# A change to a kernel

A Trainium2 kernel in raw Bass. Each change is traced through the code before it is run; then its result is given, and at the end why.

## The inputs

From the reference program:

~~~python
kernel_name = 'mk_xattn_ffn_d1_seqx_r8_776fa1'
_drawn_inputs = setup_inputs
def setup_inputs(seed: int=0):
    np.random.seed(seed)
    _w = jnp.asarray
    def _rec_inputs():
        import jax
        import jax.numpy as jnp
        _rk = jax.random.key(seed)
        x = 7.22e-05 + 1 * jax.random.normal(jax.random.fold_in(_rk, 1), (16, 128, 256), jnp.float32)
        _lenS = 128 - jax.random.randint(jax.random.fold_in(_rk, 7), (16,), 0, max(1, 128 // 4) + 1, jnp.int32)
        _lenS2 = 128 - jax.random.randint(jax.random.fold_in(_rk, 8), (16,), 0, max(1, 128 // 4) + 1, jnp.int32)
        _ctx_512P = jax.random.normal(jax.random.fold_in(_rk, 11), (16, 16, 64), jnp.float32)
        _ctx_512c = jax.random.dirichlet(jax.random.fold_in(_rk, 511), 0.3 * jnp.ones((16,), jnp.float32), (16, 128))
        _ctx_512t = jnp.einsum('bsk,bkd->bsd', _ctx_512c, _ctx_512P)
        _ctx_512t = _ctx_512t * jax.lax.rsqrt(jnp.mean(jnp.square(_ctx_512t)) + 1e-12) * 0.953939
        ctx_512 = -0.000514642 + 1.00011 * (_ctx_512t + 0.3 * jax.random.normal(jax.random.fold_in(_rk, 611), (16, 128, 64), jnp.float32))
        return (x, ctx_512)
    x, ctx_512 = _rec_inputs()
    def _L0_xattn_setup():
        import jax, jax.numpy as jnp
        import numpy as np
        import math
        NUM_Q_HEADS = 32
        NUM_KV_HEADS = 8
        key = jax.random.key(seed)
        k1, k2, k3 = jax.random.split(key, 3)
        B, S, E = (2, 256, 256)
        kv_E = NUM_KV_HEADS * (E // NUM_Q_HEADS)
        q = jax.random.normal(k1, (B, S, E), dtype=jnp.float32)
        k = jax.random.normal(k2, (B, S, kv_E), dtype=jnp.float32)
        v = jax.random.normal(k3, (B, S, kv_E), dtype=jnp.float32)
        return {'q': q, 'k': k, 'v': v}
    _L0_xattn_all = _L0_xattn_setup()
    _L0_xattn_in = {k: v for k, v in _L0_xattn_all.items() if k in ()}
    del _L0_xattn_all
    def _L0_ffn_setup():
        import jax, jax.numpy as jnp
        import numpy as np
        NUM_ACT = 2
        key = jax.random.key(seed)
        k1, k2, k3, k4, k5 = jax.random.split(key, 5)
        B, S, D, I, E = (4, 64, 256, 512, 8)
        x = jax.random.normal(k1, (B, S, D), dtype=jnp.float32)
        gate_w = jax.random.normal(k2, (E, D), dtype=jnp.float32) * 0.02
        w1 = jax.random.normal(k3, (E, I, D), dtype=jnp.float32) * 0.02
        w2 = jax.random.normal(k4, (E, D, I), dtype=jnp.float32) * 0.02
        w3 = jax.random.normal(k5, (E, I, D), dtype=jnp.float32) * 0.02
        return {'x': x, 'gate_w': gate_w, 'w1': w1, 'w2': w2, 'w3': w3}
    _L0_ffn_all = _L0_ffn_setup()
    _L0_ffn_in = {k: v for k, v in _L0_ffn_all.items() if k in ('gate_w', 'w1', 'w2', 'w3')}
    del _L0_ffn_all
    return {'x': x, 'ctx_512': ctx_512, 'L0_ffn_gate_w': _L0_ffn_in['gate_w'], 'L0_ffn_w1': _L0_ffn_in['w1'], 'L0_ffn_w2': _L0_ffn_in['w2'], 'L0_ffn_w3': _L0_ffn_in['w3']}
def setup_inputs(seed=0):
    import zlib
    import numpy as np
    out = dict(_drawn_inputs(seed))
    spreads = {}
    factors = {'L0_ffn_gate_w': 5.254, 'L0_ffn_w1': 4.615, 'L0_ffn_w2': 4.568, 'L0_ffn_w3': 4.567}
    for name, (base, spread) in spreads.items():
        noise = np.random.default_rng([zlib.crc32(name.encode()), seed]).standard_normal(out[name].shape)
        drawn = base * np.exp(spread * noise) if base else spread * noise
        out[name] = jnp.asarray(drawn.astype(out[name].dtype))
    for name, factor in factors.items():
        out[name] = (out[name] * factor).astype(out[name].dtype)
    return out
~~~

## The kernel

This version passes the check below. Parts that the changes do not touch are left out, as marked.

~~~python
from contextlib import ExitStack
import concourse.bass as bass
from concourse import mybir
from concourse.bass import IndirectOffsetOnAxis
ALU = mybir.AluOpType
ACT = mybir.ActivationFunctionType
AX = mybir.AxisListType
F32 = mybir.dt.float32
BF16 = mybir.dt.bfloat16
F32R = mybir.dt.float32r
I32 = mybir.dt.int32
U32 = mybir.dt.uint32
P = 128
B, D, KV, G, HD = 16, 256, 8, 4, 8
H = KV * G
T = B * P
E, F, TOPK = 8, 512, 2
KC, FC = D // P, F // P
EPS = 1e-5
SCALE = 1.0 / float(HD) ** 0.5
TERMS = [(0, 0), (1, 0), (2, 0), (0, 1), (1, 1), (0, 2)]
RUNS = [(0, 3), (24, 2), (40, 1)]
K_RUNS = [(0, 3), (3, 2), (5, 1)]
QK_ROWS = len(TERMS) * HD
NEG_ROW = P - 3
QUAD = 4
STRIP = P // QUAD
ROUNDS = KV // QUAD
HALF = STRIP // ROUNDS
KV_AT = [2 * (k % QUAD) + k // QUAD for k in range(KV)]
XR, KR, VR, QR = 8, 4, 3, 4
GROUPS = [(0, 1), (1, 4), (4, 8), (8, 12), (12, 16)]
UNITS = [(b, b + 2) for b in range(0, B - 2, 2)] + [(B - 2, B - 1), (B - 1, B)]
LAST = len(UNITS) - 1
def rows_gone(p):
    return sum(16 * TOPK * (hi - lo) for lo, hi in UNITS[p % 2:p + 1:2])
PAIR_OF_ONES = 1 + 0x3F80 / 2 ** 23
FILL = (1, 0, 1, 1, 1, 0, 1, 1)
REGION = T + P
RW = D + 2
SPLIT, EARLY = 512, 5
NT = (TOPK * T + E * (P - 1)) // P
RING = 4
C_ID, C_TRI, C_ONE, C_IOTA, C_BASE, C_TILE, C_END = 0, 128, 256, 384, 392, 400, 400 + NT
def constants():
    import numpy as np
    c = np.zeros((P, C_END), np.float32)
    p = np.arange(P)
    c[:, C_ID:C_ID + P] = np.eye(P)
    c[:, C_TRI:C_TRI + P] = p[:, None] < p[None, :]
    c[:, C_ONE:C_ONE + P] = 1.0
    c[:, C_IOTA:C_IOTA + E] = np.arange(E)
    c[:, C_BASE:C_BASE + E] = np.arange(E) * REGION
    c[:, C_TILE:C_TILE + NT] = np.arange(NT) * P
    i = (np.arange(B + 1)[None, :] * P + p[:, None]).astype(np.int32)
    return c, i
def build(nc, x, kT, v, gateT, w1T, w3T, w2T, cf, ci, out):
    kparts_d = nc.dram_tensor("kparts_d", (3, B * HD, KV * P), BF16, kind="Internal").ap()
    qparts_d = nc.dram_tensor("qparts_d", (B, KC, 3, P, P), BF16, kind="Internal").ap()
    slots_d = nc.dram_tensor("slots_d", (E * REGION + P, RW), F32, kind="Internal").ap()
    with ExitStack() as ctx:
        attention = ExitStack()
        def sb(name, shape, dt=F32):
            return ctx.enter_context(nc.sbuf_tensor(name, shape, dt))
        def sb1(name, shape, dt=F32):
            return attention.enter_context(nc.sbuf_tensor(name, shape, dt))
        def sem(name):
            return ctx.enter_context(nc.semaphore(name))
        def sems(name, n):
            return [sem(f"{name}{i}") for i in range(n)]
        w2 = sb("w2", [P, E * FC * D])
        gate = sb("gate", [P, KC, E])
        cst = sb("cst", [P, C_END])
        tok_id = sb("tok_id", [P, B + 1], I32)
        ident = cst[:, C_ID:C_ID + P]
        identb = sb("identb", [P, P], BF16)
        trib = sb("trib", [P, P], BF16)
        onesb = sb("onesb", [P, P], BF16)
        pad = sb("pad", [P, RW])
        cnti = sb("cnti", [P, 2, E], I32)
        ntl = sb("ntl", [P, E])
        cum = sb("cum", [P, E])
        ge = sb("ge", [P, NT, E])
        gn = sb("gn", [P, NT, E])
        te = sb("te", [P, NT])
        nx = sb("nx", [P, E])
        ta = sb("ta", [P, NT])
        row0 = sb("row0", [P, NT], I32)
        texp = sb("texp", [P, NT], I32)
        dst = sb("dst", [P, E], I32)
        w13 = sb1("w13", [P, 2, E * KC * F])
        early = sb1("early", [P, EARLY * SPLIT])
        qst_raw = sb1("qst", [P, QR * H * P // 2])
        prob = sb1("prob", [P, KV, G * P])
        qst = qst_raw[:, :].bitcast(BF16).rearrange("p (r h s) -> p r h s", r=QR, h=H)
        staging = prob[:, :, :].rearrange("p k n -> p (k n)")
# ... lines 97 to 146 left out
        bank = [ctx.enter_context(nc.psum_tensor(f"bank{i}", [P, 512], F32)) for i in range(8)]
# ... lines 148 to 181 left out
        R_LG, R_TOP, R_DLT, R_IDX, R_IDF, R_HOT = 1, 3, 4, 6, 7, 8
        ROOT0, ROOT = 11, 3
        W_PIECES = 8
        N_SPLIT = 2 * E * KC * F // SPLIT
        def split_column(m):
            return m // (N_SPLIT // 2), (m % (N_SPLIT // 2)) * SPLIT
        FIRST = RING + 1
        ROLLED = (NT - FIRST - 1) // RING
# ... lines 190 to 197 left out
        def known_below(j, n):
            return isinstance(j, int) and j < n
        def ring_count(j, r):
            return (j - r) * (16 // RING)
# ... lines 202 to 206 left out
        def held_x(b):
            return xin[:, b, :] if b < XR else xin2[:, b - XR, :]
# ... lines 209 to 211 left out
            def load_x(b):
                sp.dma_start(held_x(b), x[b * P:(b + 1) * P, :]).then_inc(in_x[b], 16)
# ... lines 214 to 220 left out
            def store_k(j):
                sp.wait_ge(k_split, (1, 3, 4)[j])
                sp.dma_start(kparts_d[j], kp[:, j, :]).then_inc(kparts_out, 16)
# ... lines 224 to 410 left out
        def _(pool):
# ... lines 412 to 440 left out
            def add_res(b):
                pool.wait_ge(y_step, 2 * b + 2)
                if b >= XR:
                    pool.wait_ge(in_res[b % 2], 16 * ((b - XR) // 2 + 1))
                if b >= 2:
                    pool.wait_ge(x2_out[b % 2], 16 * (b // 2))
                    pool.wait_ge(norm2, b - 1)
                pool.tensor_tensor(x2[:, b % 2, :], att[:, :], xin[:, b, :] if b < XR else xres[:, b % 2, :], ALU.add).then_inc(x2_ready, 1)
            def put_tokens(p):
                lo, hi = UNITS[p]
                if 2 <= p < LAST:
                    pool.wait_ge(rows_out[p % 2], rows_gone(p - 2))
                held = rows[:, lo % 4:lo % 4 + hi - lo, :, D:D + 1].rearrange("p u k o -> p u (k o)")
                pool.tensor_copy(held.bitcast(I32), tok_id[:, lo:hi, None].broadcast_to((P, hi - lo, TOPK)))\
                    .then_inc(tok_put, 1)
            def add_seen(p):
                pool.wait_ge(route, ROUTE * (p + 1))
                if p >= 1:
                    pool.wait_ge(rank_ready, p)
                lo, hi = UNITS[p]
                for b in range(lo, hi):
                    pool.wait_ge(seen_ready, b + 1)
                    pool.tensor_tensor(seen[:, (p + 1) % 2, :], seen[:, (p + (b > lo)) % 2, :], hotb[:, b - lo, :],
                                       ALU.add).then_inc(seen_ready, 1)
            def scatter(p, u):
                lo, hi = UNITS[p]
                if u == 0:
                    pool.wait_ge(pos_step, POS * (p + 1))
                    pool.wait_ge(row_copied[p % 3], 16 * (p // 3 + 1))
                    pool.wait_ge(w_step, 3 * (p + 1))
                    pool.wait_ge(tok_put, p + 1)
                for k in range(TOPK):
                    n = TOPK * u + k
                    pool.indirect_dma_start(
                        slots_d, IndirectOffsetOnAxis(ap=slot[:, p % 3, n:n + 1], axis=0),
                        rows[:, lo % 4 + u, k, :], None).then_inc(rows_out[p % 2], 16)
# ... lines 477 to 484 left out
            def root_rows(n):
                if n == 2:
                    pool.memset(mhalf[:, :], -0.5).then_inc(half, 1)
                    pool.wait_ge(half, 1)
                pool.wait_ge(guess1, n + 3)
                root(rs1, mv1, *GROUPS[n], n - 2, root1)
            def root_unit(p):
                pool.wait_ge(eps2, p + 1)
                root(rs2, mv2, *UNITS[p], p, root2)
# ... lines 494 to 499 left out
            def split_lo(n):
                w, c = split_column(n)
                pool.wait_ge(hi_done, n + 1)
                pool.tensor_tensor(wlo[:, w, c:c + SPLIT], w13[:, w, c:c + SPLIT],
                                   whi[:, w, c:c + SPLIT], ALU.subtract).then_inc(lo_pool, 1)
            clear_q(0, 0)
            clear_q(1, 0)
            q_residual2(0)
            clear_q(2, 1)
            q_residual2(1)
            clear_q(3, 2)
            q_residual2(2)
            root_rows(2)
            clear_small()
            for i in range(-2, B):
                if i % 2 == 1 and 0 <= i + 1 < B:
                    neg_split(i + 1, 3)
                if i % 2 == 0 and 0 <= i + 1 < B:
                    neg_split(i + 1, 3)
                if i == 4:
                    split_lo(1)
                if i % 2 == 1 and 0 <= i - 3 < B - 2:
                    root_unit((i - 3) // 2)
                if i % 2 == 1 and 0 <= i - 5 < B - 2:
                    scatter((i - 5) // 2, 0)
                if i == 6:
                    root_rows(4)
                if i == 6:
                    split_lo(2)
                if i % 2 == 1 and 0 <= i - 1 < B:
                    add_res(i - 1)
                if i % 2 == 1 and 0 <= i - 5 < B - 2:
                    scatter((i - 5) // 2, 1)
                if i % 2 == 0 and 0 <= i - 1 < B:
                    add_res(i - 1)
                if i % 2 == 0 and 3 <= i + 5 < B:
                    q_residual2(i + 5)
                if i % 2 == 0 and 0 <= i - 4 < B - 2:
                    add_seen((i - 4) // 2)
                if i % 2 == 1 and 0 <= i + 2 < B:
                    neg_split(i + 2, 0)
                if i == 7:
                    split_lo(4)
                if i % 2 == 0 and 0 <= i + 2 < B:
                    neg_split(i + 2, 0)
                if i % 2 == 0 and 0 <= i + 2 < B:
                    neg_split(i + 2, 1)
                if i % 2 == 1 and 0 <= i + 2 < B:
                    neg_split(i + 2, 1)
                if i % 2 == 1 and 3 <= i + 5 < B:
                    q_residual2(i + 5)
                if i % 2 == 0 and 0 <= i + 2 < B:
                    neg_split(i + 2, 2)
                if i % 2 == 1 and 0 <= i + 2 < B:
                    neg_split(i + 2, 2)
                if i % 2 == 1 and 0 <= i - 3 < B - 2:
                    put_tokens((i - 3) // 2)
                if i == 1:
                    root_rows(3)
            root_unit(7)
            add_res(15)
            root_unit(8)
            add_seen(6)
            put_tokens(7)
            scatter(6, 0)
            scatter(6, 1)
            put_tokens(8)
            add_seen(7)
            scatter(7, 0)
            scatter(8, 0)
            pool.wait_ge(pads_out, 16 * (E + 2))
            for u in range(2):
                pool.wait_ge(x2_out[u], 16 * B // 2)
            def add_out(j, r4):
                pool.wait_ge(y2_read, j + 1)
                pool.wait_ge(meta_done, j + 1)
                pool.indirect_dma_start(
                    out, IndirectOffsetOnAxis(ap=meta[:, r4, 0:1].bitcast(I32), axis=0),
                    ys[:, r4, :], None, compute_op=ALU.add).then_inc(added[r4], 16)
            for j in range(NT):
                if j >= 1:
                    pool.wait_ge(added[(j - 1) % RING], ring_count(j - 1, (j - 1) % RING) + 16)
                add_out(j, j % RING)
        @block.tensor
        def _(pe):
            pe.wait_ge(in_id, 16)
            def q_transpose(b, turned, negated, ranked):
                pe.wait_ge(norm1, b + 1)
                if turned >= 0:
                    pe.wait_ge(q_res, turned + 1)
                if negated >= 0:
                    pe.wait_ge(negT_read, negated + 1)
                if ranked >= 0:
                    pe.wait_ge(pos_step, POS * ranked + 1)
                for c in range(KC):
                    m = pe.transpose(ps_a[:, c * P:(c + 1) * P], xn1[:, b % 2, c * P:(c + 1) * P], ident)
                m.then_inc(qT_ready, 1)
            def score_group(n):
                b, g = n // KV, n % KV
                if g == 0:
                    pe.wait_ge(qst_in[b % QR], 16 * len(RUNS) * (b // QR + 1))
                    pe.wait_ge(kst_in[b % KR], 16 * (len(K_RUNS) * (b // KR + 1) + (3 if b % KR == 0 else 0)))
                if n >= 3:
                    pe.wait_ge(max_done, n - 2)
                for _ in range(FILL[g]):
                    pe.matmul(ps_s[n % 3][:, :], qst[0:NEG_ROW, b % QR, G * g, :], kst[0:NEG_ROW, b % KR, 0:G * P],
                              start=True, stop=True)
                for h in range(G * g, G * g + G):
                    m = pe.matmul(ps_s[n % 3][:, (h % G) * P:(h % G + 1) * P], qst[0:NEG_ROW, b % QR, h, :],
                                  kst[0:NEG_ROW, b % KR, g * P:(g + 1) * P], start=True, stop=True)
                m.then_inc(s_ready, 1)
            def neg_transpose(b, turned, negated, ranked):
                pe.wait_ge(neg_step, 4 * b + 4)
                if b == 0:
                    pe.wait_ge(cast_b, 2)
                if turned >= 0:
                    pe.wait_ge(q_res, turned + 1)
                if negated >= 0:
                    pe.wait_ge(negT_read, negated + 1)
                if ranked >= 0:
                    pe.wait_ge(pos_step, POS * ranked + 1)
                pe.transpose(ps_a[0:3 * H, 0:P // 2].bitcast(BF16), negp[:, b % 2].rearrange("p j h -> p (j h)"),
                             identb[:, :]).then_inc(negT_ready, 1)
            def e_products(b, k):
                if k == 0:
                    pe.wait_ge(neg_in[b % QR], 16 * (b // QR + 1))
# ... lines 626 to 628 left out
                pe.matmul(ps_e[k % 2][:, :], kst[:, b % KR, kv * P:(kv + 1) * P],
                          qst[:, b % QR, kv * G:(kv + 1) * G, :].rearrange("p h s -> p (h s)"),
                          start=True, stop=True).then_inc(e_ready, 1)
            def pv(b, r):
                if r == 0:
                    pe.wait_ge(in_v[b % VR], 16 * (b // VR + 1))
                    if b >= 1:
                        pe.wait_ge(oT_read, b)
                pe.wait_ge(exp_done, KV * b + (r + 1) * QUAD)
                for j in range(QUAD):
                    k = r * QUAD + j
                    m = pe.matmul(ps_o[j * STRIP:(j + 1) * STRIP, :], vblk[:, b % VR, k, :], prob[:, k, :],
                                  start=(r == 0), stop=(r == ROUNDS - 1))
                m.then_inc(pv_done, 1)
            def y_transpose(b, shown, copied, routed):
                pe.wait_ge(oT_read, b + 1)
                if shown >= 0:
                    pe.wait_ge(y_step, 2 * shown + 2)
                if copied >= 0:
                    pe.wait_ge(xT2_read, copied + 1)
                if routed >= 0:
                    pe.wait_ge(route, ROUTE * routed + R_LG)
                for g in range(G):
                    m = pe.transpose(ps_b[:, g * P:(g + 1) * P], oT[:, g * P:(g + 1) * P], ident)
                m.then_inc(y_ready, 1)
            def x2_transpose(p, shown, copied, routed):
                lo, hi = UNITS[p]
                pe.wait_ge(norm2, hi)
                if shown >= 0:
                    pe.wait_ge(y_step, 2 * shown + 2)
                if copied >= 0:
                    pe.wait_ge(xT2_read, copied + 1)
                if routed >= 0:
                    pe.wait_ge(route, ROUTE * routed + R_LG)
                for b in range(lo, hi):
                    for c in range(KC):
                        m = pe.transpose(ps_b[:, ((b - lo) * KC + c) * P:((b - lo) * KC + c + 1) * P],
                                         rows[:, b % 4, 0, c * P:(c + 1) * P], ident)
                m.then_inc(xT2_ready, 1)
            def logits(p, shown):
                pe.wait_ge(xT2_read, p + 1)
                if p == 0:
                    pe.wait_ge(in_small, 32)
                if shown >= 0:
                    pe.wait_ge(y_step, 2 * shown + 2)
                lo, hi = UNITS[p]
                for u in range(hi - lo):
                    for c in range(KC):
                        m = pe.matmul(ps_b[:, u * E:(u + 1) * E], xn2T[:, u, c, :], gate[:, c, :],
                                      start=(c == 0), stop=(c == KC - 1))
                m.then_inc(lg_ready, 1)
            def ranks(p, turned, negated, ranked):
                lo, hi = UNITS[p]
                pe.wait_ge(route, ROUTE * (p + 1))
                pe.wait_ge(seen_ready, lo + 1)
                if p == 0:
                    pe.wait_ge(const_b, 2)
                if turned >= 0:
                    pe.wait_ge(q_res, turned + 1)
                if negated >= 0:
                    pe.wait_ge(negT_read, negated + 1)
                if ranked >= 0:
                    pe.wait_ge(pos_step, POS * ranked + 1)
                for u in range(hi - lo):
                    held = ps_a[:, u * E:(u + 1) * E]
                    pe.matmul(held, trib[:, :], hotb[:, u, :], start=True, stop=False)
                    if u == 1:
                        pe.matmul(held, onesb[:, :], hotb[:, 0, :], start=False, stop=False)
                    m = pe.matmul(held, onesb[:, :], seen[:, p % 2, :], start=False, stop=True)
                m.then_inc(rank_ready, 1)
# ... lines 699 to 702 left out
            for i in range(-2, B):
                if i >= 0:
                    e_products(i, 0)
                if 8 * i + 17 < KV * B:
                    score_group(8 * i + 17)
                if i >= 0:
                    e_products(i, 1)
                if i % 2 == 1 and 0 <= i - 5 < B - 2:
                    ranks((i - 5) // 2, max(2, min(i + 4, B - 1)), min(i, B - 1), (i - 7) // 2)
                if i % 2 == 0 and 0 <= i - 4 < B - 2:
                    logits((i - 4) // 2, min(i - 2, B - 1))
                if i % 2 == 1 and 0 <= i - 1 < B:
                    pv(i - 1, 1)
                if 8 * i + 18 < KV * B:
                    score_group(8 * i + 18)
                if i >= 0:
                    e_products(i, 2)
                if i % 2 == 0 and 0 <= i - 1 < B:
                    pv(i - 1, 1)
                if 8 * i + 19 < KV * B:
                    score_group(8 * i + 19)
                if i >= 0:
                    e_products(i, 3)
                if i % 2 == 0 and 0 <= i + 1 < B:
                    neg_transpose(i + 1, max(2, min(i + 4, B - 1)), min(i, B - 1), (i - 6) // 2)
                if i % 2 == 1 and 0 <= i + 1 < B:
                    neg_transpose(i + 1, max(2, min(i + 4, B - 1)), min(i, B - 1), (i - 5) // 2)
                if 8 * i + 20 < KV * B:
                    score_group(8 * i + 20)
                if i >= 0:
                    e_products(i, 4)
                if i % 2 == 0 and 0 <= i - 1 < B:
                    y_transpose(i - 1, min(i - 2, B - 1), (i - 4) // 2, (i - 4) // 2)
                if i % 2 == 1 and 0 <= i - 1 < B:
                    y_transpose(i - 1, min(i - 2, B - 1), (i - 5) // 2, (i - 5) // 2)
                if 8 * i + 21 < KV * B:
                    score_group(8 * i + 21)
                if i % 2 == 0 and 3 <= i + 5 < B:
                    q_transpose(i + 5, max(2, min(i + 4, B - 1)), min(i + 1, B - 1), (i - 6) // 2)
                if i >= 0:
                    e_products(i, 5)
                if i % 2 == 1 and 3 <= i + 5 < B:
                    q_transpose(i + 5, max(2, min(i + 4, B - 1)), min(i + 1, B - 1), (i - 5) // 2)
                if 8 * i + 22 < KV * B:
                    score_group(8 * i + 22)
                if i >= 0:
                    e_products(i, 6)
                if 8 * i + 23 < KV * B:
                    score_group(8 * i + 23)
                if i % 2 == 1 and 0 <= i < B:
                    pv(i, 0)
                if i % 2 == 0 and 0 <= i < B:
                    pv(i, 0)
                if i >= 0:
                    e_products(i, 7)
                if 8 * i + 24 < KV * B:
                    score_group(8 * i + 24)
                if i % 2 == 1 and 0 <= i - 3 < B - 2:
                    x2_transpose((i - 3) // 2, min(i - 1, B - 1), (i - 5) // 2, (i - 5) // 2)
            logits(6, 14)
            pv(15, 1)
            y_transpose(15, 14, 6, 6)
            x2_transpose(7, 15, 6, 6)
            logits(7, 15)
            ranks(6, 15, 15, 5)
            x2_transpose(8, 15, 7, 7)
            logits(8, 15)
            ranks(7, 15, 15, 6)
            ranks(8, 15, 15, 7)
            for n, held in enumerate((seen[:, LAST % 2, :], hotb[:, 0, :])):
                m = pe.matmul(ps_b[:, 0:E], onesb[:, :], held, start=(n == 0), stop=(n == 1))
            m.then_inc(cnt_ready, 1)
            pe.wait_ge(table, TABLE)
            pe.wait_ge(in_w2, 16 * W_PIECES)
            def tile_transpose(j, r4):
                pe.wait_ge(xs_in[r4], ring_count(j, r4) + 16)
                if not known_below(j, 1):
                    pe.wait_ge(xhi_done, j)
                    pe.wait_ge(xlo_done, j)
                for c in range(KC):
                    m = pe.transpose(ps_x[:, c * P:(c + 1) * P], xs[:, r4, c * P:(c + 1) * P], ident)
                m.then_inc(xT_ready, 1)
            def tile_h(j, u, w, e, bank_, done, used):
                pe.wait_ge(xhi_done, j + 1)
                if not known_below(j, 2):
                    pe.wait_ge(used, j - 1)
                for x_, w_ in ((xhi, whi), (xhi, wlo), (xlo, whi)):
                    if w_ is wlo and known_below(j, 1):
                        pe.wait_ge(lo_pool, 3)
                        pe.wait_ge(lo_late, (w + 1) * (N_SPLIT // 2) - 3)
                    if x_ is xlo:
                        pe.wait_ge(xlo_done, j + 1)
                    for c in range(KC):
                        m = pe.matmul(bank_[u][:, :], x_[:, u, c * P:(c + 1) * P],
                                      w_[:, w, bass.ds(e * (KC * F) + c * F, F)],
                                      start=(w_ is whi and x_ is xhi and c == 0), stop=(x_ is xlo and c == KC - 1))
                m.then_inc(done, 1)
            def g_transpose(j, u):
                pe.wait_ge(g_done, j + 1)
                if not known_below(j, 1):
                    pe.wait_ge(gT_read, j)
                for c in range(FC):
                    m = pe.transpose(ps_g[:, c * P:(c + 1) * P], gat[:, u, c * P:(c + 1) * P], ident)
                m.then_inc(gT_ready, 1)
            def tile_y(j, u, e):
                pe.wait_ge(gT_read, j + 1)
                if not known_below(j, 1):
                    pe.wait_ge(y2_read, j)
                for c in range(FC):
                    m = pe.matmul(ps_y[:, 0:D], gT[:, c, :], w2[:, bass.ds(e * (FC * D) + c * D, D)],
                                  start=(c == 0), stop=(c == FC - 1))
                m.then_inc(y2_ready, 1)
            def expert(j):
                return pe.value_load(texp[0:1, bass.ds(j, 1)], min_val=0, max_val=E - 1)
            def tile(j, u, r4):
                e = expert(j)
                tile_h(j, u, 0, e, ps_h1, h1_ready, sil_done)
                if not known_below(j, 1):
                    g_transpose(j - 1, 1 - u)
                tile_h(j, u, 1, e, ps_h3, h3_ready, g_done)
                if not (isinstance(j, int) and j == NT - 1):
                    tile_transpose(j + 1, (r4 + 1) % RING)
                if not known_below(j, 1):
                    tile_y(j - 1, 1 - u, expert(j - 1))
            tile_transpose(0, 0)
            tile_loop(pe, tile)
# ... lines 829 to 831 left out
        def _(act):
# ... lines 833 to 836 left out
            def load_x(b):
                act.dma_start(held_x(b), x[b * P:(b + 1) * P, :]).then_inc(in_x[b], 16)
# ... lines 839 to 859 left out
            def q_part2(b):
                act.wait_ge(q_res, b + 1)
                act.activation(qp[:, b % 2, :, 1, :], qres[:, :, :], ACT.Copy).then_inc(q_part, 1)
            def copy_oT(b):
                act.wait_ge(pv_done, ROUNDS * (b + 1))
                if b >= 1:
                    act.wait_ge(y_ready, b)
                act.activation(oT[:, :], ps_o[:, :], ACT.Copy).then_inc(oT_read, 1)
            def copy_x2T(p):
                n = (UNITS[p][1] - UNITS[p][0]) * D
                act.wait_ge(xT2_ready, p + 1)
                if p >= 1:
                    act.wait_ge(lg_ready, p)
                act.activation(xn2T[:, :, :, :].rearrange("p u c s -> p (u c s)")[:, 0:n], ps_b[:, 0:n], ACT.Copy)\
                    .then_inc(xT2_read, 1)
# ... lines 875 to 880 left out
            def split_hi(n):
                w, c = split_column(n)
                piece, r = n // 2, (n - EARLY) // 4
                act.wait_ge(in_w13[piece % 2], 16 * (piece // 2 + 1))
                if r >= QR:
                    act.wait_ge(pv_done, ROUNDS * B)
                elif r >= 0:
                    act.wait_ge(e_ready, 8 * (max(b for b in range(B) if b % QR == r) + 1))
                act.activation(whi[:, w, c:c + SPLIT], w13[:, w, c:c + SPLIT], ACT.Copy).then_inc(hi_done, 1)
            def normal1(b):
# ... lines 891 to 897 left out
                act.activation(xn1[:, b % 2, :].rearrange("p (c d h) -> p c h d", c=KC, d=HD),
                               held_x(b).rearrange("p (c h d) -> p c h d", c=KC, d=HD),
                               ACT.Identity, scale=rs1[:, 1, b:b + 1], bias=rs1[:, 4, b:b + 1]).then_inc(norm1, 1)
            def normal2(b):
                p = min(b // 2, B // 2 - 1 + b % 2)
                act.wait_ge(root2, ROOT * (LAST + 1 if b == B - 1 else p + 1))
                if 2 <= p < LAST:
                    act.wait_ge(rows_out[p % 2], rows_gone(p - 2))
                    act.wait_ge(xT2_ready, p - 1)
                act.activation(rows[:, b % 4, 0, 0:D], x2[:, b % 2, :], ACT.Identity, scale=rs2[:, 1, b:b + 1],
                               bias=rs2[:, 4, b:b + 1]).then_inc(norm2, 1)
            def weight_exp(p):
                act.wait_ge(route, ROUTE * p + R_DLT)
                if p >= 1:
                    act.wait_ge(w_step, 3 * p)
                n = UNITS[p][1] - UNITS[p][0]
                act.activation(dlt[:, 1, 0:n], dlt[:, 0, 0:n], ACT.Exp).then_inc(w_exp, 1)
# ... lines 915 to 931 left out
            for i in range(-2, B):
# ... lines 933 to 938 left out
                if i % 2 == 1 and 0 <= i - 1 < B:
                    copy_oT(i - 1)
                if i == 2:
                    split_hi(0)
                if i == 14:
                    split_hi(6)
                if i == 4:
                    split_hi(2)
                if i >= 0:
                    exps(i, 2)
                if i % 2 == 0 and 0 <= i - 1 < B:
                    copy_oT(i - 1)
                if i % 2 == 1 and 0 <= i + 1 < B:
                    copy_negT(i + 1)
                if i % 2 == 0 and 0 <= i - 4 < B - 2:
                    weight_exp((i - 4) // 2)
                if i == 3:
                    split_hi(1)
                if i % 2 == 0 and 0 <= i + 1 < B:
                    copy_negT(i + 1)
                if i >= 0:
                    exps(i, 3)
                if i >= 0:
                    exps(i, 4)
                if i == 5:
                    split_hi(4)
                if i % 2 == 1 and 0 <= i - 3 < B - 2:
                    normal2(i - 3)
                if i % 2 == 1 and 3 <= i + 5 < B:
                    q_part1(i + 5)
                if i % 2 == 0 and 3 <= i + 5 < B:
                    q_part1(i + 5)
                if i >= 0:
                    exps(i, 5)
                if i % 2 == 1 and 0 <= i - 3 < B - 2:
                    normal2(i - 2)
                if i % 2 == 0 and 3 <= i + 5 < B:
                    q_part2(i + 5)
                if i == 14:
                    split_hi(7)
                if i >= 0:
                    exps(i, 6)
                if i % 2 == 0 and 3 <= i + 6 < B:
                    normal1(i + 6)
                if i % 2 == 1 and 3 <= i + 5 < B:
                    q_part2(i + 5)
                if i >= 0:
                    exps(i, 7)
                if i % 2 == 1 and 0 <= i - 3 < B - 2:
                    copy_x2T((i - 3) // 2)
                if i == 12:
                    split_hi(5)
                if i % 2 == 1 and 3 <= i + 6 < B:
                    normal1(i + 6)
                if i == 15:
                    split_hi(9)
                if i == 14:
                    split_hi(8)
            split_hi(10)
            split_hi(11)
            split_hi(12)
            copy_oT(15)
            split_hi(13)
            weight_exp(6)
            split_hi(14)
            split_hi(15)
            normal2(14)
            split_hi(16)
            copy_x2T(7)
            split_hi(17)
            split_hi(18)
            split_hi(19)
            split_hi(20)
            weight_exp(7)
            normal2(15)
            split_hi(21)
            copy_x2T(8)
            split_hi(22)
            split_hi(23)
            split_hi(24)
            split_hi(25)
            split_hi(26)
            split_hi(27)
            split_hi(28)
            weight_exp(8)
            split_hi(29)
            split_hi(30)
            split_hi(31)
            def copy_xhi(j, u):
                act.wait_ge(xT_ready, j + 1)
                if not known_below(j, 2):
                    act.wait_ge(h3_ready, j - 1)
                act.activation(xhi[:, u, :], ps_x[:, 0:D], ACT.Copy).then_inc(xhi_done, 1)
            def silu(j, u):
                act.wait_ge(h1_ready, j + 1)
                if not known_below(j, 1):
                    act.wait_ge(g_done, j)
                act.activation(sil, ps_h1[u][:, :], ACT.Silu).then_inc(sil_done, 1)
            def copy_gT(j):
                act.wait_ge(gT_ready, j + 1)
                if not known_below(j, 1):
                    act.wait_ge(y2_ready, j)
                act.activation(gT.rearrange("p c s -> p (c s)"), ps_g[:, :], ACT.Copy).then_inc(gT_read, 1)
            def tile(j, u, r4):
                silu(j, u)
                if not known_below(j, 1):
                    copy_gT(j - 1)
                if not (isinstance(j, int) and j == NT - 1):
                    copy_xhi(j + 1, 1 - u)
            pad_experts(act, 1)
            copy_xhi(0, 0)
            tile_loop(act, tile)
            copy_gT(NT - 1)
            for r4 in range(RING):
                act.wait_ge(added[r4], 16 * len(range(r4, NT, RING)))
        @block.vector
        def _(dve):
            def stats(n, src, st, mv, done):
                dve.bn_stats(st, src).then_inc(done, 1)
                dve.wait_ge(done, 2 * n + 1)
                dve.bn_aggr(mv, st).then_inc(done, 1)
            def stats1(b):
                dve.wait_ge(in_x[b], 16)
                stats(b, held_x(b), stat1[:, b, :], mv1[:, b, :], ln1)
            def stats2(b):
                dve.wait_ge(x2_ready, b + 1)
                stats(b, x2[:, b % 2, :], stat2[:, b, :], mv2[:, b, :], ln2)
            def add_eps(rs, mv, lo, hi, done):
                dve.tensor_scalar(rs[:, 0, lo:hi], mv[:, lo:hi, 1], EPS, None, ALU.add).then_inc(done, 1)
            def first_guess(rs, lo, hi, n, done):
                dve.wait_ge(done, n)
                dve.tensor_scalar(rs[:, 1, lo:hi].bitcast(I32), rs[:, 0, lo:hi].bitcast(I32), -0.5,
                                  float(0x5F3759DF), ALU.mult, ALU.add).then_inc(done, 1)
            def guess_rows(n):
                lo, hi = GROUPS[n]
                dve.wait_ge(ln1, 2 * hi)
                add_eps(rs1, mv1, lo, hi, guess1)
                if n < 2:
                    first_guess(rs1, lo, hi, 2 * n + 1, guess1)
            def guess_unit(p):
                lo, hi = UNITS[p]
                dve.wait_ge(ln2, 2 * hi)
                add_eps(rs2, mv2, lo, hi, eps2)
# ... lines 1082 to 1101 left out
            def maxima(n):
# ... lines 1103 to 1106 left out
                dve.tensor_reduce(negm[:, b % 2, g * G:(g + 1) * G],
                                  ps_s[(8 * b + g) % 3][:, :].rearrange("p (h t) -> p h t", h=G), AX.X, ALU.max,
                                  negate=True).then_inc(max_done, 1)
            def normalise(b, k):
                y = ps_b[:, :].rearrange("p (g k c) -> p g k c", g=G, k=KV)
                r = rden[:, :].rearrange("p (g k) -> p g k", g=G)
                if k == 0:
                    dve.wait_ge(y_ready, b + 1)
                    dve.reciprocal(r, y[:, :, :, HD]).then_inc(y_step, 1)
                    return
                dve.wait_ge(y_step, 2 * b + 1)
                if b >= 1:
                    dve.wait_ge(x2_ready, b)
                dve.tensor_tensor(att[:, :].rearrange("p (k g d) -> p g k d", g=G, d=HD),
                                  y[:, :, :, 0:HD], r[:, :, :, None].broadcast_to((P, G, KV, HD)), ALU.mult)\
                    .then_inc(y_step, 1)
            def read_logits(p):
                n = ROUTE * p
                dve.wait_ge(lg_ready, p + 1)
                dve.tensor_copy(lg[:, :, :].rearrange("p u e -> p (u e)"), ps_b[:, 0:2 * E]).then_inc(route, 1)
                dve.wait_ge(route, n + R_LG)
                dve.max(top[:, 0, :], lg[:, 0, :]).then_inc(route, 1)
                dve.max(top[:, 1, :], lg[:, 1, :]).then_inc(route, 1)
            def choose(p):
                n = ROUTE * p
                dve.wait_ge(route, n + R_TOP)
                if p >= 1:
                    dve.wait_ge(w_exp, p)
                dve.tensor_tensor(dlt[:, 0, :], top[:, :, 1], top[:, :, 0], ALU.subtract).then_inc(route, 1)
                for u in range(2):
                    dve.max_index(topi[:, u, :], top[:, u, :], lg[:, u, :]).then_inc(route, 1)
                dve.wait_ge(route, n + R_IDX)
                dve.tensor_copy(topf[:, :, :], topi[:, :, 0:TOPK]).then_inc(route, 1)
            def mark(p):
                n = ROUTE * p
                dve.wait_ge(route, n + R_IDF)
                if p >= 1:
                    dve.wait_ge(pos_step, POS * (p - 1) + 2)
                dve.tensor_tensor(hot[:, :, :, :].rearrange("p u k e -> p (u k) e"),
                                  cst[:, None, C_IOTA:C_IOTA + E].broadcast_to((P, 2 * TOPK, E)),
                                  topf[:, :, :].rearrange("p u k -> p (u k)")[:, :, None]
                                  .broadcast_to((P, 2 * TOPK, E)), ALU.is_equal).then_inc(route, 1)
                dve.wait_ge(route, n + R_HOT)
                if p >= 1:
                    dve.wait_ge(seen_ready, UNITS[p][0] + 1)
                    dve.wait_ge(rank_ready, p)
                dve.tensor_tensor(hotb[:, :, :], hot[:, :, 0, :], hot[:, :, 1, :], ALU.add).then_inc(route, 1)
            def split_lo(n):
                w, c = split_column(n)
                dve.wait_ge(hi_done, n + 1)
                dve.tensor_tensor(wlo[:, w, c:c + SPLIT], w13[:, w, c:c + SPLIT],
                                  whi[:, w, c:c + SPLIT], ALU.subtract).then_inc(lo_late, 1)
            def weigh(p):
                lo, hi = UNITS[p]
                held = rows[:, lo % 4:lo % 4 + hi - lo]
                dve.wait_ge(w_exp, p + 1)
                if 2 <= p < LAST:
                    dve.wait_ge(rows_out[p % 2], rows_gone(p - 2))
                dve.tensor_scalar(dlt[:, 2, 0:hi - lo], dlt[:, 1, 0:hi - lo], 1.0, None, ALU.add).then_inc(w_step, 1)
                dve.wait_ge(w_step, 3 * p + 1)
                dve.reciprocal(held[:, :, 0, D + 1], dlt[:, 2, 0:hi - lo]).then_inc(w_step, 1)
                dve.wait_ge(w_step, 3 * p + 2)
                dve.tensor_tensor(held[:, :, 1, D + 1], dlt[:, 1, 0:hi - lo], held[:, :, 0, D + 1], ALU.mult)\
                    .then_inc(w_step, 1)
            def pad_rows():
                dve.wait_ge(cnt_ready, 1)
                dve.tensor_tensor(dst[:, :], ps_b[:, 0:E], cst[:, C_BASE:C_BASE + E], ALU.add).then_inc(table, DST)
            def place(p):
                n = POS * p
                dve.wait_ge(rank_ready, p + 1)
                dve.tensor_tensor(pos[:, :, :], ps_a[:, 0:2 * E].rearrange("p (u e) -> p u e", u=2),
                                  cst[:, None, C_BASE:C_BASE + E].broadcast_to((P, 2, E)), ALU.add)\
                    .then_inc(pos_step, 1)
                dve.wait_ge(pos_step, n + 1)
                dve.tensor_tensor(posk[:, :, :, :], hot[:, :, :, :],
                                  pos[:, :, None, :].broadcast_to((P, 2, TOPK, E)), ALU.mult).then_inc(pos_step, 1)
                dve.wait_ge(pos_step, n + 2)
                if p >= 3:
                    dve.wait_ge(rows_out[(p - 3) % 2], rows_gone(p - 3))
                with nc.allow_low_precision(reason="slot numbers are whole and below 2**24"):
                    dve.tensor_reduce(slot[:, p % 3, :], posk[:, :, :, :].rearrange("p u k e -> p (u k) e"),
                                      AX.X, ALU.add).then_inc(pos_step, 1)
# ... lines 1189 to 1221 left out
            for i in range(-2, B):
# ... lines 1223 to 1226 left out
                if i % 2 == 1 and 0 <= i - 5 < B - 2:
                    place((i - 5) // 2)
                if 8 * i + 18 < KV * B:
                    maxima(8 * i + 18)
                if i == 2:
                    split_lo(0)
                if i == 5:
                    guess_rows(4)
                if i % 2 == 0 and 0 <= i - 4 < B - 2:
                    choose((i - 4) // 2)
                if 8 * i + 19 < KV * B:
                    maxima(8 * i + 19)
                if i % 2 == 1 and 0 <= i - 1 < B:
                    normalise(i - 1, 0)
                if 8 * i + 20 < KV * B:
                    maxima(8 * i + 20)
                if i == 14:
                    split_lo(5)
                if i % 2 == 0 and 0 <= i - 1 < B:
                    normalise(i - 1, 0)
                if i == 15:
                    split_lo(7)
                if 8 * i + 21 < KV * B:
                    maxima(8 * i + 21)
                if i % 2 == 0 and 0 <= i - 4 < B - 2:
                    mark((i - 4) // 2)
                if i % 2 == 0 and 3 <= i + 5 < B:
                    q_residual1(i + 5)
                if i % 2 == 0 and 0 <= i - 1 < B:
                    normalise(i - 1, 1)
                if i % 2 == 1 and 3 <= i + 5 < B:
                    q_residual1(i + 5)
                if i % 2 == 1 and 0 <= i - 1 < B:
                    normalise(i - 1, 1)
                if 8 * i + 22 < KV * B:
                    maxima(8 * i + 22)
                if 8 * i + 23 < KV * B:
                    maxima(8 * i + 23)
                if i % 2 == 0 and 0 <= i - 1 < B:
                    stats2(i - 1)
                if i % 2 == 1 and 8 <= i + 11 < B:
                    stats1(i + 11)
                if 8 * i + 24 < KV * B:
                    maxima(8 * i + 24)
                if i == 5:
                    split_lo(3)
                if i % 2 == 1 and 0 <= i - 1 < B:
                    stats2(i - 1)
                if i % 2 == 0 and 0 <= i - 4 < B - 2:
                    weigh((i - 4) // 2)
                if i % 2 == 0 and 0 <= i - 2 < B - 2:
                    guess_unit((i - 2) // 2)
                if i == 1:
                    guess_rows(3)
                if i % 2 == 0 and 8 <= i + 11 < B:
                    stats1(i + 11)
                if i == 14:
                    split_lo(6)
            split_lo(8)
            read_logits(6)
            split_lo(9)
            guess_unit(7)
            choose(6)
            split_lo(10)
            split_lo(11)
            normalise(15, 0)
            mark(6)
            normalise(15, 1)
            stats2(15)
            guess_unit(8)
            weigh(6)
            split_lo(12)
            read_logits(7)
            choose(7)
            place(6)
            split_lo(13)
            mark(7)
            split_lo(14)
            split_lo(15)
            split_lo(16)
            place(7)
            split_lo(17)
            read_logits(8)
            weigh(7)
            choose(8)
            mark(8)
            weigh(8)
            place(8)
            pad_rows()
            step = [DST]
            def link(ins):
                step[0] += 1
                ins.then_inc(table, 1)
                dve.wait_ge(table, step[0])
            bc = (P, NT, E)
            link(dve.tensor_scalar(cnti[:, 0, :], ps_b[:, 0:E], float(P - 1), None, ALU.add))
            link(dve.tensor_scalar(cnti[:, 1, :], cnti[:, 0, :], -P, None, ALU.bitwise_and))
            link(dve.tensor_copy(ntl[:, :], cnti[:, 1, :]))
            link(dve.tensor_tensor_scan(cum[:, :], cst[:, C_ONE:C_ONE + E], ntl[:, :], 0.0, ALU.mult, ALU.add))
            first_rows = cst[:, C_TILE:C_TILE + NT]
            link(dve.tensor_tensor(ge[:, :, :], first_rows[:, :, None].broadcast_to(bc),
                                   cum[:, None, :].broadcast_to(bc), ALU.is_ge))
            link(dve.tensor_scalar(nx[:, :], ntl[:, :], -1.0, float(REGION), ALU.mult, ALU.add))
            link(dve.tensor_tensor(gn[:, :, :], ge[:, :, :], nx[:, None, :].broadcast_to(bc), ALU.mult))
            link(dve.tensor_reduce(ta[:, :], gn[:, :, :], AX.X, ALU.add))
            link(dve.tensor_tensor(ta[:, :], ta[:, :], first_rows, ALU.add))
            link(dve.tensor_scalar(row0[:, :], ta[:, :], float(E * REGION), None, ALU.min))
            link(dve.tensor_reduce(te[:, :], ge[:, :, :], AX.X, ALU.add))
            link(dve.tensor_scalar(texp[:, :], te[:, :], float(E - 1), None, ALU.min))
            split_lo(18)
            split_lo(19)
            split_lo(20)
            split_lo(21)
            split_lo(22)
            split_lo(23)
            split_lo(24)
            split_lo(25)
            split_lo(26)
            split_lo(27)
            split_lo(28)
            split_lo(29)
            split_lo(30)
            split_lo(31)
            def copy_meta(j, r4):
                dve.wait_ge(xs_in[r4], ring_count(j, r4) + 16)
                if not known_below(j, RING):
                    dve.wait_ge(added[r4], ring_count(j, r4))
                dve.tensor_copy(meta[:, r4, :], xs[:, r4, D:D + 2]).then_inc(meta_done, 1)
            def gate_h(j, u):
                dve.wait_ge(sil_done, j + 1)
                dve.wait_ge(h3_ready, j + 1)
                if not known_below(j, 2):
                    dve.wait_ge(gT_ready, j - 1)
                dve.tensor_tensor(gat[:, u, :], ps_h3[u][:, :], sil, ALU.mult).then_inc(g_done, 1)
            def scale_y(j, r4):
                dve.wait_ge(y2_ready, j + 1)
                dve.wait_ge(meta_done, j + 1)
                if not known_below(j, RING):
                    dve.wait_ge(added[r4], ring_count(j, r4))
                dve.tensor_scalar(ys[:, r4, :], ps_y[:, 0:D], meta[:, r4, 1:2], None, ALU.mult).then_inc(y2_read, 1)
            def copy_xlo(j, u):
                dve.wait_ge(xhi_done, j + 1)
                if not known_below(j, 2):
                    dve.wait_ge(h3_ready, j - 1)
                dve.tensor_tensor(xlo[:, u, :], ps_x[:, 0:D], xhi[:, u, :], ALU.subtract).then_inc(xlo_done, 1)
            def tile(j, u, r4):
                gate_h(j, u)
                if not (isinstance(j, int) and j == NT - 1):
                    copy_xlo(j + 1, 1 - u)
                copy_meta(j, r4)
                if not known_below(j, 1):
                    scale_y(j - 1, (r4 - 1) % RING)
            copy_xlo(0, 0)
            tile_loop(dve, tile)
            scale_y(NT - 1, (NT - 1) % RING)
def kernel(x, ctx_512, L0_ffn_gate_w, L0_ffn_w1, L0_ffn_w2, L0_ffn_w3):
    import numpy as np
    import concourse.bacc as bacc
    from concourse.bass_utils import run_bass_kernel_spmd
    x, c = np.asarray(x), np.asarray(ctx_512)
    gw, w1, w2, w3 = (np.asarray(a) for a in (L0_ffn_gate_w, L0_ffn_w1, L0_ffn_w2, L0_ffn_w3))
    def up(w):
        return w.reshape(E, F, KC, P).transpose(3, 0, 2, 1).reshape(P, E * KC * F)
    def lay_values(c):
        strips = np.zeros((T, KV, STRIP), np.float32)
        for k, kv in enumerate(KV_AT):
            first = k // QUAD * HALF
            strips[:, k, first:first + HD] = c.reshape(T, KV, HD)[:, kv]
# ... lines 1395 to 1410 left out
    args = [nc.dram_tensor(n, a.shape, mybir.dt.from_np(a.dtype), kind="ExternalInput").ap()
            for n, a in arrays.items()]
    out = nc.dram_tensor("out_rows", (T + P, D), F32, kind="ExternalOutput").ap()
# ... lines 1414 to 1417 left out
~~~

## The check

Each version is built for the chip and then run in the instruction-level simulator with its race detector on. The run must end, and the outputs must be finite and agree with the reference within bounds. A version can fail by a data race, a semaphore race, a deadlock, NaN or inf, wrong values, a read of memory that it has not written, or a refusal by the build. The simulator fills memory that was never written with NaN and refuses most reads of bytes that still belong to an earlier tile.

## Change 1, to the kernel above

~~~diff
--- before.py
+++ after.py
@@ -35,7 +35,7 @@
 def rows_gone(p):
     return sum(16 * TOPK * (hi - lo) for lo, hi in UNITS[p % 2:p + 1:2])
 PAIR_OF_ONES = 1 + 0x3F80 / 2 ** 23
-FILL = (1, 0, 1, 1, 1, 0, 1, 1)
+FILL = (1, 0, 0, 1, 0, 0, 1, 0)
 REGION = T + P
 RW = D + 2
 SPLIT, EARLY = 512, 5
@@ -558,13 +558,13 @@
                     root_rows(3)
             root_unit(7)
             add_res(15)
+            add_seen(6)
             root_unit(8)
-            add_seen(6)
             put_tokens(7)
             scatter(6, 0)
+            add_seen(7)
             scatter(6, 1)
             put_tokens(8)
-            add_seen(7)
             scatter(7, 0)
             scatter(8, 0)
             pool.wait_ge(pads_out, 16 * (E + 2))
@@ -759,8 +759,8 @@
                     score_group(8 * i + 24)
                 if i % 2 == 1 and 0 <= i - 3 < B - 2:
                     x2_transpose((i - 3) // 2, min(i - 1, B - 1), (i - 5) // 2, (i - 5) // 2)
+            pv(15, 1)
             logits(6, 14)
-            pv(15, 1)
             y_transpose(15, 14, 6, 6)
             x2_transpose(7, 15, 6, 6)
             logits(7, 15)
@@ -994,33 +994,33 @@
                     split_hi(9)
                 if i == 14:
                     split_hi(8)
+            copy_oT(15)
             split_hi(10)
             split_hi(11)
+            normal2(14)
+            weight_exp(6)
             split_hi(12)
-            copy_oT(15)
+            copy_x2T(7)
             split_hi(13)
-            weight_exp(6)
             split_hi(14)
+            weight_exp(7)
             split_hi(15)
-            normal2(14)
+            normal2(15)
             split_hi(16)
-            copy_x2T(7)
+            copy_x2T(8)
             split_hi(17)
             split_hi(18)
             split_hi(19)
             split_hi(20)
-            weight_exp(7)
-            normal2(15)
             split_hi(21)
-            copy_x2T(8)
             split_hi(22)
             split_hi(23)
             split_hi(24)
             split_hi(25)
+            weight_exp(8)
             split_hi(26)
             split_hi(27)
             split_hi(28)
-            weight_exp(8)
             split_hi(29)
             split_hi(30)
             split_hi(31)
@@ -1282,37 +1282,32 @@
                     stats1(i + 11)
                 if i == 14:
                     split_lo(6)
+            guess_unit(7)
             split_lo(8)
             read_logits(6)
+            choose(6)
+            normalise(15, 0)
+            normalise(15, 1)
+            mark(6)
             split_lo(9)
-            guess_unit(7)
-            choose(6)
-            split_lo(10)
-            split_lo(11)
-            normalise(15, 0)
-            mark(6)
-            normalise(15, 1)
             stats2(15)
             guess_unit(8)
-            weigh(6)
-            split_lo(12)
             read_logits(7)
             choose(7)
             place(6)
-            split_lo(13)
+            weigh(6)
             mark(7)
-            split_lo(14)
-            split_lo(15)
-            split_lo(16)
-            place(7)
-            split_lo(17)
+            split_lo(10)
+            split_lo(11)
+            split_lo(12)
+            weigh(7)
             read_logits(8)
-            weigh(7)
             choose(8)
             mark(8)
+            place(7)
+            pad_rows()
             weigh(8)
             place(8)
-            pad_rows()
             step = [DST]
             def link(ins):
                 step[0] += 1
@@ -1333,6 +1328,11 @@
             link(dve.tensor_scalar(row0[:, :], ta[:, :], float(E * REGION), None, ALU.min))
             link(dve.tensor_reduce(te[:, :], ge[:, :, :], AX.X, ALU.add))
             link(dve.tensor_scalar(texp[:, :], te[:, :], float(E - 1), None, ALU.min))
+            split_lo(13)
+            split_lo(14)
+            split_lo(15)
+            split_lo(16)
+            split_lo(17)
             split_lo(18)
             split_lo(19)
             split_lo(20)
~~~

### Trace

1. Hunks in order.
 - `FILL`: filler matmul counts per score group, writing bank `ps_s[n % 3]`.
 - Pool tail: `add_seen(6)` moves before `root_unit(8)`, and `add_seen(7)` before `scatter(6, 1)`. Touched: `seen`, `seen_ready`, waits on `route` and `rank_ready`.
 - PE tail: `pv(15, 1)` moves before `logits(6, 14)` (`ps_o`, `ps_b`, `pv_done`, `lg_ready`).
 - ACT tail: `copy_oT(15)`, `normal2`, `weight_exp` and `copy_x2T` move earlier among the `split_hi` calls.
 - DVE tail: `read_logits`, `choose`, `mark`, `weigh`, `place`, `pad_rows` and `split_lo` are reordered. `split_lo(13)` to `split_lo(17)` move behind the table chain.

2. `FILL`. Each filler matmul has `start=True` and writes `ps_s[n % 3]` after the `max_done` wait; the real matmuls then overwrite every column with `start=True`. Counts of 0 remove only overwritten results. No semaphore increment sits on a filler.

3. Units: seven pairs (0,2) to (12,14), then (14,15) and (15,16), so `LAST` is 8.

4. PE tail. Does `pv(15, 1)` first hold anything back? It waits `exp_done` 128, which ACT supplies in its loop before its tail. `logits(6, 14)` waits `xT2_read` 7, given by `copy_x2T(6)` at i = 15. Both are met.

5. ACT tail, front part. `copy_oT(15)` waits `pv_done` 32, from step 4. `normal2(14)` has p = 7 and waits `root2` for `root_unit(7)`, which needs `guess_unit(7)`, now first in the DVE tail. It also waits `rows_out[1]` for unit 5, scattered at i = 15. `weight_exp(6)` waits for `choose(6)` and `w_step` 18 (`weigh(5)` at i = 14). `choose(6)` needs only `read_logits(6)` and `split_lo(8)` (`hi_done` 9, met in the loop). No cycle here.

6. DVE, unit 6. `normalise(15, 0)` needs `y_transpose(15)`, whose `route` wait is met by `read_logits(6)`. `mark(6)` waits `pos_step` for `place(5)`, run at i = 15, and `seen_ready` 13, given by `add_seen(5)` at i = 14. `split_lo(9)` needs `hi_done` 10, met. `stats2(15)` needs `add_res(15)`, which is before `add_seen(6)` on Pool. `add_seen(6)` needs `mark(6)`, already issued.

7. DVE, unit 7. `read_logits(7)` needs `copy_x2T(7)`, behind `split_hi(12)`. `choose(7)` now precedes `weigh(6)`. Could it spoil `dlt`? It writes `dlt[:, 0, :]` after `w_exp` 7, while `weigh(6)` reads `dlt[:, 1]`; `weight_exp(7)` overwrites that only after `w_step` 21, the end of `weigh(6)`. `place(6)` needs `ranks(6)`, whose `route` wait is `mark(6)`. `mark(7)` then waits `pos_step` `POS * 6 + 2`, given by `place(6)`, and `seen_ready` 15 from `add_seen(6)`. All closed.

8. DVE, unit 8. The new order is `weigh(7)`, `read_logits(8)`, `choose(8)`, `mark(8)`, `place(7)`. Does `mark(8)` find its count? It runs `dve.wait_ge(pos_step, POS * (p - 1) + 2)` with p = 8, so `POS * 7 + 2`. `POS` is defined in an omitted line, but `place` makes three increments per call and expects `n + 1` with `n = POS * p` after its first one. A larger constant would hang `place(1)` in the passing code, and a smaller one would release consumers early, so it is 3. The wait is for 23.

9. Who has incremented by then? `place(0)` to `place(6)` give 21. Counts 22 and 23 come from the first two instructions of `place(7)`, which stands after `mark(8)` in the same DVE stream. The old text had `place(7)` well before `mark(8)`. The wait at 23 stands in front of the only instructions that could meet it, and no other printed line increments `pos_step`.

10. Spread of the stall. `add_seen(8)` does not exist; `ranks(8)` waits `route` `ROUTE * 9`, never reached, so PE stops, `cnt_ready` never comes, and Pool stops in `scatter(7, 0)` for `pos_step` 24.

11. Earlier faults? Pool's `add_seen(7)` overwrites `seen[:, 0]` after `rank_ready` 7, so after `ranks(6)` read it; `scatter(6, 1)` touches different buffers. `normal2(15)` writes row slot 3, whose occupant, block 11, left with `rows_gone(5)`. ACT's `weight_exp(8)` needs `choose(8)` and `weigh(7)`, both reached. `copy_rows`, `root` and `tile_loop` are left out, and nothing rests on them.

12. Weighing. The self-blocking wait of `mark(8)` on `pos_step` 23 is certain on every schedule, and the accesses traced before it are ordered. A deadlock is forecast.

Verdict before the run: it deadlocks (chance of passing: 3 in 100).

### Result

The version deadlocked.

~~~text
DeadlockException: Deadlock detected!
simulate(): machine quiescent with 6 timeline(s) still parked — deadlock:
  Core 0: DVE waits for an instruction of its own.
  The program has branches, so an instruction said to be still to come may never run.
  Core 0: DVE is stuck at I-6283 (TensorTensor, kernel.py:1145): pos_step (Sem190) is 21 and must be >= 23. DVE I-6289 (TensorTensor, kernel.py:1177) would add 1, but comes 3 instructions after this wait, on the same engine; 5 more instructions would add to it.
  Core 0: SP is stuck at I-432 (TensorLoad, kernel.py:205): table (Sem192) is 0 and must be >= 1. DVE I-6296 (TensorTensor, kernel.py:1173) would add 1, but comes 7 instructions after I-6283, where DVE is stuck; 12 more instructions would add to it.
  Core 0: PE is stuck at I-3155 (EventSemaphore, just before kernel.py:694): route (Sem185) is 79 and must be >= 81. DVE I-6283 (TensorTensor, kernel.py:1145) would add 1, but DVE is stuck at it; 1 more instruction would add to it.
  Core 0: ACT is stuck at I-5214 (TensorLoad, kernel.py:205): table (Sem192) is 0 and must be >= 1. DVE I-6296 (TensorTensor, kernel.py:1173) would add 1, but comes 7 instructions after I-6283, where DVE is stuck; 12 more instructions would add to it.
  Core 0: PL is stuck at I-1247 (EventSemaphore, just before kernel.py:474): pos_step (Sem190) is 21 and must be >= 24. DVE I-6289 (TensorTensor, kernel.py:1177) would add 1, but comes 3 instructions after I-6283, where DVE is stuck; 5 more instructions would add to it.
~~~

## Trying a fix

Step 9 of the trace found this fault. The DVE lines say it: `pos_step` is 21, `mark(8)` needs 23, and the adding I-6289 comes 3 instructions later on DVE. The SP, PE, ACT and Pool waits follow. `place(7)` has to precede `mark(8)`.

~~~diff
--- before.py
+++ after.py
@@ -1304,6 +1304,6 @@
             read_logits(8)
             choose(8)
+            place(7)
             mark(8)
-            place(7)
             pad_rows()
             weigh(8)
~~~

`place(7)` needs `rank_ready` 8, and `ranks(7)` needs `mark(7)` and no part of `mark(8)`. It then gives `pos_step` 22 to 24, so `mark(8)` and `ranks(8)` can go on, and `cnt_ready` precedes `pad_rows()`. ACT had already passed `weight_exp(8)`, which `weigh(8)` needs. The remaining risk is a race the stall hid, in the early pad rows against `scatter(8, 0)`; those rows should be disjoint, so a pass is likely. Chance of passing: 90 in 100.

The patched version passed the check.

The run confirms that `place(7)` before `mark(8)` ends the deadlock and that no further fault stood behind it in the check; the patched version was not run on a chip. The patch cures the fault and gives up only the order of these two calls. Any place between `mark(7)` and `mark(8)` would satisfy the count. That the early pad rows are disjoint from those of `scatter(8, 0)` was likely, resting partly on left-out lines.

## Why change 1 failed

The rule is in `mark`: its wait for `POS * (p - 1) + 2` guards `hot`, which the second instruction of `place(p - 1)` reads and `mark(p)` rewrites. Before change 1, `place(7)` stood ahead of `mark(8)` on DVE, so the count was always met.

A chip would be harmed too: the Trainium skill calls VectorE's queue strict FIFO and lists unsatisfiable semaphore waits as a cause of hangs.

The trace in hindsight. The forecast before the run of change 1 was right, and steps 8 and 9 decided it. The message also bears out step 10's `ranks(8)` and `pos_step` 24. The patched version passed, so no second fault lay behind the first in the check, and the trace had named none.

Step 5 is false in "`choose(6)` needs only `read_logits(6)` and `split_lo(8)`": the code also has `dve.wait_ge(w_exp, p)`, here 6. `weight_exp(5)` at i = 14 meets it, so the conclusion stands.

Step 8 inferred `POS` from a left-out definition; the message settles it. The claim that `hi_done` 9 is met in the loop holds on the printed lines alone, which show nine `split_hi` calls in ACT's loop. The tenth, for step 6's `hi_done` 10, is either a left-out `split_hi(3)` or `split_hi(10)` in the tail, and DVE's arrival at `mark(8)` shows that the count came.

Step 11 goes too far in "nothing rests on them". Step 5 relies on `root_unit(7)` raising `root2` through the left-out `root`, and step 10 has Pool pass the `row_copied` wait of `scatter(6, 0)`, whose increments are not printed. The deadlock itself needs neither, and the places where DVE and Pool stopped show that both counts came.

To carry over. When calls are reordered within one engine's stream, work out each moved or overtaken call's wait value and check that the increments it needs from that same stream still precede it.
